# A change to a kernel

A Trainium2 kernel in raw Bass. Each change is traced through the code before it is run; then its result is given, and at the end why.

## The inputs

From the reference program:

~~~python
kernel_name = 'mk_decoder_postln_d1_seqx_r8_83a17e'
~~~

The reference program's inputs, by name, type and shape:

~~~text
x: float32 [16, 128, 128]
ctx_1024: float32 [16, 128, 128]
L0_attn_Wq: float32 [128, 128]
L0_attn_Wk: float32 [128, 128]
L0_attn_Wv: float32 [128, 128]
L0_attn_Wb: float32 [128, 4]
L0_attn_wq_conv: float32 [128, 4]
L0_attn_wk_conv: float32 [128, 4]
L0_attn_wv_conv: float32 [128, 4]
L0_attn_fir_long: float32 [4, 32, 64]
L0_attn_fir_short: float32 [4, 32, 5]
L0_attn_Wg1: float32 [144, 128]
L0_attn_bg1: float32 [128]
L0_attn_Wg2: float32 [128, 4]
L0_attn_bg2: float32 [4]
L0_attn_logit_temp: float32 [1]
L0_attn_conv_res_logit: float32 [4]
L0_attn_Wres: float32 [128, 4]
L0_attn_bres: float32 [4]
L0_attn_Wog1: float32 [136, 64]
L0_attn_bog1: float32 [64]
L0_attn_Wog2: float32 [64, 1]
L0_attn_bog2: float32 [1]
L0_attn_norm_w: float32 [32]
L0_attn_Wo: float32 [128, 128]
L0_xattn_Wq: float32 [128, 128]
L0_xattn_Wk: float32 [128, 128]
L0_xattn_Wv: float32 [128, 128]
L0_ffn_Wg: float32 [128, 8]
L0_ffn_W1: float32 [8, 128, 256]
L0_ffn_b1: float32 [8, 256]
L0_ffn_W2: float32 [8, 256, 128]
L0_ffn_b2: float32 [8, 128]
~~~

## The kernel

This version passes the check below. Parts that the changes do not touch are left out, as marked.

~~~python
from contextlib import ExitStack
import concourse.bass as bass
from concourse import mybir
F32 = mybir.dt.float32
I32 = mybir.dt.int32
ALU = mybir.AluOpType
ACT = mybir.ActivationFunctionType
AX = mybir.AxisListType
B, L, D = 16, 128, 128
H, DH = 4, 32
G = 4
NG = B // G
N = G * L
NP = B * H
GP = G * H
CH = 32
NC = L // CH
E, HID = 8, 256
NQKV = 3 * D
TAPS = 4
LONG, SHORT = 64, 5
PAD = SHORT - 1
EPS = 1e-5
FLOOR = 0.02
RSQRT_GUESS = float(0x5F3759DF)
WB = {}
# ... lines 27 to 31 left out
WB_N = _at
RB = {}
# ... lines 34 to 37 left out
RB_N = _at
CB = {}
# ... lines 40 to 43 left out
CB_N = _at
def decoder_kernel(nc, x, ctx_in, wbundle, rbundle, cbundle, ws, wog2, taps_long, w1, w2, b2, tables, decay,
                   blocks_dram, inverse_dram, out):
    stack = ExitStack()
    with stack:
        def sb(name, shape, dt=F32):
            return stack.enter_context(nc.sbuf_tensor(name, shape, dt))
        def sem(name):
            return stack.enter_context(nc.semaphore(name))
# ... lines 53 to 74 left out
        def w_of(name):
            a, b = WB[name]
            return wb[:, a:b]
        def r_of(name):
            a, b = RB[name]
            return rb[:, a:b]
        def c_of(name, i=0):
            a, _ = CB[name]
            return cb[:, a + i:a + i + 1]
# ... lines 84 to 112 left out
        sumq = sb("sumq", [128, NP])
        sm1 = sb("sm1", [128, NP])
        sm2 = sb("sm2", [128, NP])
        st_all = sb("st_all", [128, B, 16])
        old = [[toep[:, :, :, :].rearrange("p a b c -> p (a b c)"), 0, 2 * 16 * L],
               [as_t[:, :, :, :].rearrange("p a b c -> p (a b c)"), 0, NP * 2 * L],
               [early[:, :], 0, 3 * NP * CH]]
        def over(n, parts=128):
            for region in old:
                memory, a, size = region
                if a + n <= size:
                    region[1] += n
                    return memory[0:parts, a:a + n]
            raise AssertionError("no room")
        def over3(b, c, parts=128):
            return over(b * c, parts).rearrange("p (b c) -> p b c", b=b)
        xa = over3(G, D)
        xa_c = over3(G, L)
        c_g = over3(G, D)
        c_c = over3(G, L)
        vh = over3(G, D)
        kr = over3(G, L)
        kt = over3(G, L)
        assert [region[1] > 0 for region in old] == [True, False, False]
        old[0][1] = 2 * 16 * L
        st = over3(G, 32)
        st2 = over3(G, 32)
        st_c = over(N, 32)
        st2_c = over(N, 32)
        h1 = over(N)
        h2 = over(N, 64)
        lg = over3(G, 4)
        pe4 = over3(G, 4)
        pw = over3(G, 4)
        red = over(G)
# ... lines 148 to 166 left out
        score = over3(G, E)
        sct = over(N, E)
        hid = over(2 * 2 * N).rearrange("p (s k n) -> p s k n", s=2, k=2)
        acc = over3(G, D)
        fin = over3(G, D)
        ps = [stack.enter_context(nc.psum_tensor(f"bank{i}", [128, 512], F32)) for i in range(8)]
        def bank(i, b=G):
            return ps[i][:, :].rearrange("p (b c) -> p b c", b=b)
        w_in = sem("w_in")
        w_late = sem("w_late")
        x_in = sem("x_in")
        toep_in = [sem("toep_in0"), sem("toep_in1")]
        blocks_out = sem("blocks_out")
        blocks_in = sem("blocks_in")
        inverse_out = sem("inverse_out")
        inverse_in = sem("inverse_in")
        xa_in = sem("xa_in")
        ctx_loaded = sem("ctx_loaded")
        stored = sem("stored")
        dve_step = sem("dve_step")
        pool_step = sem("pool_step")
        act_step = sem("act_step")
        names = ("ident_ready pool_const act_const dve_const "
                 "vrev_ps vrev_kept xt_ps xc_ready proj_ready proj_free silu_ready zsum_ready tanh_ready sq_ready k_ready kb_ready "
                 "vb_ready v_kept q_ps q_c kh_ps kh_cready kb_ps kb_c gram_ps gram_kept "
                 "solved fir_ps fir_kept a_ps r_ready d_ps u_ready o_ps delta_ready "
                 "xat_ps xac_ready vt_ps vc_ready short_ps short_ready ssq_ready sums_ready stats_ready st_ready st2v_ready st_ps "
                 "stc_ready h1_ps h1_ready logit_ps lmax_ready exp_ready o_ready osq_ready ostats_ready st2_ps "
                 "st2c_ready h2_ps h2_ready z_ps og_tanh on_ready ont_ps onc_ready wo_ps x1_ready "
                 "ct_ps cc_ready vh_ps vh_ready k_rot_ps kr_ready x1t_ps x1c_ready qx_ps qr_ready sc_ps sct_ready "
                 "att_ps x2_ready "
                 "x2t_ps x2c_ready route_ps rmax_ready rexp_ready score_ready scoret_ps scoret_ready "
                 "binit_ps hid_ps hid_ready y_ps y_added fin_ready").split()
        s = {n: sem(n) for n in names}
        CREDITS = {
            "pe": {"proj_ready": 1, "q_ps": 1, "kh_ps": 1, "kb_ps": 1, "gram_ps": 1,
                   "z_ps": 1, "st_ps": 1, "st2_ps": 1, "y_ps": 2},
            "act": {"kb_c": 1, "proj_free": 2, "onc_ready": 1, "hid_ready": 2},
            "dve": {"vb_ready": 1, "gram_kept": H, "x1_ready": 1, "x2_ready": 1, "ostats_ready": 1, "y_added": 2,
                    "fin_ready": 1},
            "pool": {"v_kept": 1},
        }
        credit = {n: k for of in CREDITS.values() for n, k in of.items()}
        def give_credits(eng, who):
            for n, k in CREDITS[who].items():
                eng.sem_inc(s[n], k)
        settled = {who: sem("settled_" + who) for who in ("act", "dve")}
        def settle(eng, who):
            eng.sem_inc(settled[who], 1)
        block = stack.enter_context(nc.Block())
        EARLY_LOADS, LATE_LOADS = 4, 8
        @block.sync
        def _(sp):
            sp.sem_inc(stored, 16)
            def every_partition(source, a, n):
                return bass.AP(tensor=source.tensor, offset=a, ap=[[0, 128], [1, n]])
            sp.dma_start(x_g[:, :, :], x[0:G].rearrange("b t c -> t b c")).then_inc(x_in, 16)
            for dst, source in ((wb[:, :], wbundle),
                                (rb[:, :], every_partition(rbundle, 0, RB_N)),
                                (wtap[:, :, :].rearrange("p t n -> p (t n)"),
                                 every_partition(rbundle, RB_N, TAPS * NQKV)),
                                (cb[:, :], cbundle)):
                sp.dma_start(dst, source).then_inc(w_in, 16)
            for dst, source in ((ws_sb[:, :], ws), (wog2_sb[:, :], wog2),
                                (tab[:, :, :], tables), (decay_sb[:, :], decay), (b2_sb[:, :], b2),
                                (w1_sb[:, :, :], w1.rearrange("e d h -> d e h")),
                                (w2_sb[:, :, 0, :], w2[:, 0:128, :].rearrange("e h d -> h e d")),
                                (w2_sb[:, :, 1, :], w2[:, 128:256, :].rearrange("e h d -> h e d"))):
                sp.dma_start(dst, source).then_inc(w_late, 16)
            with sp.Fori(1, NG) as g:
                sp.wait_ge(s["xt_ps"], g)
                sp.dma_start(x_g[:, :, :], x[bass.ds(g * G, G)].rearrange("b t c -> t b c")).then_inc(x_in, 16)
            for g in range(NG):
                sp.wait_ge(s["gram_kept"], 2 * H * (g + 1) + credit["gram_kept"])
                for n in range(NC):
                    rows = slice(CH * n, CH * n + CH)
                    sp.dma_start(blocks_dram[GP * g:GP * g + GP, n].rearrange("r j i -> j r i"),
                                 as_t[rows, GP * g:GP * g + GP, 0, rows]).then_inc(blocks_out, 16)
            sp.wait_ge(blocks_out, 16 * NG * NC)
            sp.wait_ge(s["v_kept"], NG + credit["v_kept"])
            sp.wait_ge(s["vb_ready"], NG + credit["vb_ready"])
            sp.dma_start(blk[:, :, :, :].rearrange("p a j i -> p (a j i)"),
                         blocks_dram.rearrange("r n j i -> (r n j i)").rearrange("(p m) -> p m", p=128)
                         ).then_inc(blocks_in, 16)
            sp.wait_ge(s["solved"], 1)
            sp.dma_start(inverse_dram.rearrange("r n j i -> (r n j i)").rearrange("(p m) -> p m", p=128),
                         inv[:, :, :, :].rearrange("p a j i -> p (a j i)")).then_inc(inverse_out, 16)
            sp.wait_ge(inverse_out, 16)
            for n in range(NC):
                rows = slice(CH * n, CH * n + CH)
                sp.dma_start(inv_t[rows, :, :], inverse_dram[:, n].rearrange("r j i -> j r i")).then_inc(inverse_in, 16)
            sp.wait_ge(s["fir_ps"], D // 16)
            sp.dma_start(xa, x[0:G].rearrange("b t c -> t b c")).then_inc(xa_in, 16)
            sp.dma_start(c_g, ctx_in[0:G].rearrange("b t c -> t b c")).then_inc(ctx_loaded, 16)
            def load_x(g):
                sp.wait_ge(s["x1_ready"], g + credit["x1_ready"])
                sp.dma_start(xa, x[bass.ds(g * G, G)].rearrange("b t c -> t b c")).then_inc(xa_in, 16)
            def load_ctx(g):
                sp.wait_ge(s["ct_ps"], g)
                sp.dma_start(c_g, ctx_in[bass.ds(g * G, G)].rearrange("b t c -> t b c")).then_inc(ctx_loaded, 16)
            def store(g):
                sp.wait_ge(s["fin_ready"], g + 1 + credit["fin_ready"])
                sp.dma_start(out[bass.ds(g * G, G)].rearrange("b t c -> t b c"), fin).then_inc(stored, 16)
            load_ctx(1)
            load_x(1)
            with sp.Fori(2, NG) as g:
                load_ctx(g)
                load_x(g)
                store(g - 2)
            store(NG - 2)
            store(NG - 1)
            sp.wait_ge(stored, 16 * (NG + 1))
        @block.gpsimd
        def _(pool):
            give_credits(pool, "pool")
            pool.memset(ident[:, :], 0.0).then_inc(pool_step, 1)
            pool.memset(masks[:, :, :], 1.0).then_inc(pool_step, 1)
            pool.memset(tie[:, :, :, :], 1.0).then_inc(pool_step, 1)
            pool.memset(xc_pad[:, :, :], 0.0).then_inc(pool_step, 1)
            pool.memset(vc_pad[:, :, :], 0.0).then_inc(pool_step, 1)
            pool.memset(kh_c[:, :, :, :], 0.0).then_inc(pool_step, 1)
            pool.memset(inv[:, :, :, :], 0.0).then_inc(pool_step, 1)
            for k, scale in enumerate((1 / D, 1 / (H * DH * DH), 1 / D, 1 / H)):
                pool.memset(stat_scale[:, :].rearrange("p (a k) -> p a k", k=4)[:, :, k], scale).then_inc(pool_step, 1)
# ... lines 291 to 306 left out
            with pool.Fori(0, NG) as g:
                pool.wait_ge(s["silu_ready"], (g + 1) * G)
                pool.tensor_copy(src[:, bass.ds(g * G, G), 3, :], qkv_g[:, :, 2 * D:3 * D]).then_inc(s["v_kept"], 1)
            pool.wait_ge(s["delta_ready"], NG)
            pool.memset(st, 0.0).then_inc(pool_step, 1)
# ... lines 312 to 314 left out
            with pool.Fori(0, NG) as g:
                pool.wait_ge(s["st_ps"], g + credit["st_ps"])
                pool.tensor_copy(st[:, :, 0:16], st_all[:, bass.ds(g * G, G), :]).then_inc(s["st_ready"], 1)
                pool.wait_ge(s["st2_ps"], g + credit["st2_ps"])
                pool.tensor_copy(st2[:, :, 4:8], st_all[:, bass.ds(g * G, G), 12:16]).then_inc(s["st2v_ready"], 1)
        @block.tensor
        def _(pe):
            give_credits(pe, "pe")
            def transposes(dst, source, rows=128):
                for b in range(G):
                    last = pe.transpose(ps[dst][0:rows, b * L:(b + 1) * L], source[:, b, :], ident[:, :])
                return last
# ... lines 327 to 372 left out
                    pe.wait_ge(s["vc_ready"], g)
                    if g >= 3:
                        pe.wait_ge(s["short_ready"], g - 2)
                    for b in range(G):
                        for k in range(SHORT):
                            last = pe.matmul(bank(2 + (g - 1) % 2)[:, b, :], v_columns[(g - 1) % 2][:, b, k:k + L],
                                             diag_short[:, k, :], start=(k == 0), stop=(k == SHORT - 1))
                    last.then_inc(s["short_ps"], 1)
            for k in range(D // 16):
                pe.wait_ge(toep_in[k % 2], 16 * (k // 2 + 1))
                if k == 4:
                    pe.wait_ge(s["short_ready"], NG)
                for c in range(16):
                    last = pe.matmul(ps[k // 2][:, (k % 2 * 16 + c) * B:(k % 2 * 16 + c + 1) * B],
                                     toep[:, k % 2, c, :], src[:, :, 2, k * 16 + c], start=True, stop=True)
                last.then_inc(s["fir_ps"], 1)
            def xat(g):
                pe.wait_ge(xa_in, 16 * (g + 1))
                pe.wait_ge(s["onc_ready"], g + credit["onc_ready"])
                transposes(0, xa).then_inc(s["xat_ps"], 1)
            def source_gate(g):
                pe.wait_ge(s["xac_ready"], g + 1)
                pe.wait_ge(s["x1_ready"], g + credit["x1_ready"])
                pe.matmul(ps[1][:, :], w_of("g1"), xa_c.rearrange("p b t -> p (b t)"), start=True, stop=False)
                pe.wait_ge(s["st_ready"], g + 1)
                transposes(0, st, 32).then_inc(s["st_ps"], 1)
                pe.wait_ge(s["stc_ready"], g + 1)
                pe.matmul(ps[1][:, :], ws_sb[:, 0:D], st_c, start=False, stop=True).then_inc(s["h1_ps"], 1)
            def source_logits(g):
                pe.wait_ge(s["h1_ready"], g + 1)
                for b in range(G):
                    last = pe.matmul(ps[0][:, b * 4:b * 4 + 4], h1[:, b * L:(b + 1) * L], w_of("g2"),
                                     start=True, stop=True)
                last.then_inc(s["logit_ps"], 1)
                pe.matmul(ps[1][0:64, :], w_of("og1"), xa_c.rearrange("p b t -> p (b t)"), start=True, stop=False)
            def output_gate(g):
                pe.wait_ge(s["ostats_ready"], g + 1 + credit["ostats_ready"])
                pe.wait_ge(s["st2v_ready"], g + 1)
                transposes(0, st2, 32).then_inc(s["st2_ps"], 1)
                pe.wait_ge(s["st2c_ready"], g + 1)
                pe.matmul(ps[1][0:64, :], ws_sb[:, D:D + 64], st2_c, start=False, stop=True).then_inc(s["h2_ps"], 1)
            def output_z(g):
                pe.wait_ge(s["h2_ready"], g + 1)
                for b in range(G):
                    last = pe.matmul(ps[0][:, b:b + 1], h2[:, b * L:(b + 1) * L], wog2_sb[:, :], start=True, stop=True)
                last.then_inc(s["z_ps"], 1)
            def ont(g):
                pe.wait_ge(s["on_ready"], g + 1)
                transposes(0, on_g).then_inc(s["ont_ps"], 1)
            def wo(g):
                pe.wait_ge(s["onc_ready"], g + 1 + credit["onc_ready"])
                for b in range(G):
                    last = pe.matmul(bank(1)[:, b, :], on_c[:, b, :], wo_n[:, :], start=True, stop=True)
                last.then_inc(s["wo_ps"], 1)
            def ct(g):
                pe.wait_ge(ctx_loaded, 16 * (g + 1))
                pe.wait_ge(s["x2_ready"], g + credit["x2_ready"])
                transposes(2, c_g).then_inc(s["ct_ps"], 1)
            def values(g):
                pe.wait_ge(s["cc_ready"], g + 1)
                for b in range(G):
                    last = pe.matmul(bank(2)[:, b, :], c_c[:, b, :], w_of("xv"), start=True, stop=True)
                last.then_inc(s["vh_ps"], 1)
            def keys(g):
                pe.wait_ge(s["vh_ready"], g + 1)
                pe.matmul(ps[2][:, :], w_of("xk"), c_c.rearrange("p b t -> p (b t)"), start=True, stop=True)
                pe.matmul(ps[3][:, :], w_of("xkr"), c_c.rearrange("p b t -> p (b t)"),
                          start=True, stop=True).then_inc(s["k_rot_ps"], 1)
            def x1t(g):
                pe.wait_ge(s["x1_ready"], g + 1 + credit["x1_ready"])
                pe.wait_ge(s["kr_ready"], g + 1)
                transposes(2, x1).then_inc(s["x1t_ps"], 1)
            def queries(g):
                pe.wait_ge(s["x1c_ready"], g + 1)
                pe.matmul(ps[2][:, :], w_of("xq"), x1_c.rearrange("p b t -> p (b t)"), start=True, stop=True)
                pe.matmul(ps[3][:, :], w_of("xqr"), x1_c.rearrange("p b t -> p (b t)"),
                          start=True, stop=True).then_inc(s["qx_ps"], 1)
            def scores(g):
                pe.wait_ge(s["qr_ready"], g + 1)
                for b in range(G):
                    last = pe.matmul(bank(3)[:, b, :], kr[:, b, :], qr[:, b, :], start=True, stop=True)
                last.then_inc(s["sc_ps"], 1)
            def attend(g):
                pe.wait_ge(s["sct_ready"], g + 1)
                for b in range(G):
                    last = pe.matmul(bank(2)[:, b, :], sc_t[:, b, :], vh[:, b, :], start=True, stop=True)
                last.then_inc(s["att_ps"], 1)
            def x2t(g):
                pe.wait_ge(s["x2_ready"], g + 1 + credit["x2_ready"])
                transposes(3, x2).then_inc(s["x2t_ps"], 1)
            def route(g):
                pe.wait_ge(s["x2c_ready"], g + 1)
                for b in range(G):
                    last = pe.matmul(ps[3][:, b * E:(b + 1) * E], x2_c[:, b, :], w_of("route"), start=True, stop=True)
                last.then_inc(s["route_ps"], 1)
            def second_biases(g):
                pe.wait_ge(s["score_ready"], g + 1)
                for b in range(G):
                    last = pe.transpose(ps[3][0:E, b * L:(b + 1) * L], score[:, b, :], ident[:, :])
                last.then_inc(s["scoret_ps"], 1)
                pe.wait_ge(s["scoret_ready"], g + 1)
                for b in range(G):
                    last = pe.matmul(bank(3)[:, b, :], sct[:, b * L:(b + 1) * L], b2_sb[:, :], start=True, stop=True)
                last.then_inc(s["binit_ps"], 1)
            def hidden(g, e):
                for half in range(2):
                    pe.wait_ge(s["hid_ready"], g * 2 * E + 2 * e + half - 1 + credit["hid_ready"])
                    pe.matmul(ps[4 + half][:, :], w1_sb[:, e, half * 128:half * 128 + 128],
                              x2_c.rearrange("p b t -> p (b t)"), start=True, stop=True).then_inc(s["hid_ps"], 1)
            def result(g, e):
                pe.wait_ge(s["hid_ready"], g * 2 * E + 2 * e + 2 + credit["hid_ready"])
                pe.wait_ge(s["y_added"], g * E + e - 1 + credit["y_added"])
                for b in range(G):
                    for half in range(2):
                        last = pe.matmul(bank(6 + e % 2)[:, b, :], hid[:, e % 2, half, b * L:(b + 1) * L],
                                         w2_sb[:, e, half, :], start=(half == 0), stop=(half == 1))
                last.then_inc(s["y_ps"], 1)
            pe.wait_ge(inverse_in, 16 * NC)
            pe.wait_ge(s["gram_kept"], 2 * H * NG + credit["gram_kept"])
# ... lines 492 to 514 left out
            ct(0)
            xat(0)
            values(0)
            keys(0)
            for g in range(NG):
                pe.wait_ge(s["u_ready"], (NC - 1) * NG + g + 1)
                if g < 2:
                    pe.wait_ge(s["r_ready"], (NC - 1) * NG)
                else:
                    pe.wait_ge(s["delta_ready"], g - 1)
                for r in range(GP):
                    last = pe.matmul(ps[4 + g % 2][:, r * DH:(r + 1) * DH], as_t[:, GP * g + r, 1, :],
                                     u[:, GP * g + r, :], start=True, stop=True)
                last.then_inc(s["o_ps"], 1)
            pe.wait_ge(s["delta_ready"], NG)
            source_gate(0)
            source_logits(0)
            output_gate(0)
            output_z(0)
            ont(0)
            wo(0)
            def step(g, experts_left):
                p, q = g - 1, g - 2
                x1t(p)
                if experts_left:
                    result(q, 5)
                queries(p)
                xat(g)
                if experts_left:
                    hidden(q, 7)
                source_gate(g)
                if experts_left:
                    result(q, 6)
                scores(p)
                source_logits(g)
                attend(p)
                if experts_left:
                    result(q, 7)
                x2t(p)
                route(p)
                hidden(p, 0)
                hidden(p, 1)
                result(p, 0)
                second_biases(p)
                ct(g)
                hidden(p, 2)
                result(p, 1)
                output_gate(g)
                hidden(p, 3)
                values(g)
                result(p, 2)
                output_z(g)
                hidden(p, 4)
                keys(g)
                result(p, 3)
                ont(g)
                hidden(p, 5)
                wo(g)
                result(p, 4)
                hidden(p, 6)
            step(1, False)
            with pe.Fori(2, NG) as g:
                step(g, True)
            p, q = NG - 1, NG - 2
            x1t(p)
            result(q, 5)
            queries(p)
            hidden(q, 7)
            result(q, 6)
            scores(p)
            attend(p)
            result(q, 7)
            x2t(p)
            route(p)
            hidden(p, 0)
            hidden(p, 1)
            result(p, 0)
            second_biases(p)
            for e in range(2, E):
                hidden(p, e)
                result(p, e - 1)
            result(p, E - 1)
        @block.scalar
        def _(act):
            give_credits(act, "act")
            def toeplitz(k):
                source = bass.AP(tensor=taps_long.tensor, offset=k * 16 * (2 * L - 1),
                                 ap=[[1, 128], [2 * L - 1, 16], [1, L]])
                act.dma_start(toep[:, k % 2, :, :], source).then_inc(toep_in[k % 2], 16)
# ... lines 604 to 614 left out
            act.wait_ge(act_step, 5)
            act.sem_inc(s["act_const"], 1)
            act.wait_ge(pool_step, 13)
            with act.Fori(0, NG) as g:
# ... lines 619 to 639 left out
                settle(act, "act")
                act.activation(src[:, bass.ds(g * G, G), 2, :], bank(3), ACT.Copy).then_inc(s["vrev_kept"], 1)
                act.wait_ge(s["kh_ps"], v + credit["kh_ps"])
                for h in range(H):
# ... lines 644 to 649 left out
            def x_columns(g):
                act.wait_ge(s["xat_ps"], g + 1)
                act.wait_ge(s["z_ps"], g + credit["z_ps"])
                act.activation(xa_c, bank(0), ACT.Copy).then_inc(s["xac_ready"], 1)
            def source_gate(g):
                act.wait_ge(s["st_ps"], g + 1 + credit["st_ps"])
                act.activation(st_c, ps[0][0:32, :], ACT.Copy).then_inc(s["stc_ready"], 1)
                act.wait_ge(s["h1_ps"], g + 1)
                act.activation(h1, ps[1][:, :], ACT.Gelu, bias=c_of("bg1")).then_inc(s["h1_ready"], 1)
            def source_exp(g):
                act.wait_ge(s["lmax_ready"], g + 1)
                act.activation(pe4, lg, ACT.Exp).then_inc(s["exp_ready"], 1)
            def square_mixture(g):
                act.wait_ge(s["o_ready"], g + 1)
                act.activation(sq_g[:, 0:G, :], o_g, ACT.Square).then_inc(s["osq_ready"], 1)
            def output_gate(g):
                act.wait_ge(s["st2_ps"], g + 1 + credit["st2_ps"])
                act.activation(st2_c, ps[0][0:32, :], ACT.Copy).then_inc(s["st2c_ready"], 1)
                act.wait_ge(s["h2_ps"], g + 1)
                act.activation(h2, ps[1][0:64, :], ACT.Gelu, bias=cb[0:64, CB["bog1"][0]:CB["bog1"][1]]
                               ).then_inc(s["h2_ready"], 1)
            def output_tanh(g):
                act.wait_ge(s["z_ps"], g + 1 + credit["z_ps"])
                act.activation(og, ps[0][:, 0:G], ACT.Tanh, scale=0.5, bias=half_bog2[:, :]).then_inc(s["og_tanh"], 1)
            def on_columns(g):
                act.wait_ge(s["ont_ps"], g + 1)
                act.activation(on_c, bank(0), ACT.Copy).then_inc(s["onc_ready"], 1)
            def ctx_columns(g):
                act.wait_ge(s["ct_ps"], g + 1)
                act.activation(c_c, bank(2), ACT.Copy).then_inc(s["cc_ready"], 1)
            def keep_values(g):
                act.wait_ge(s["vh_ps"], g + 1)
                act.activation(vh, bank(2), ACT.Copy).then_inc(s["vh_ready"], 1)
            def x1_columns(g):
                act.wait_ge(s["x1t_ps"], g + 1)
                act.activation(x1_c, bank(2), ACT.Copy).then_inc(s["x1c_ready"], 1)
            def x2_columns(g):
                act.wait_ge(s["x2t_ps"], g + 1)
                act.activation(x2_c, bank(3), ACT.Copy).then_inc(s["x2c_ready"], 1)
            def route_exp(g):
                act.wait_ge(s["rmax_ready"], g + 1)
                act.activation(score, ex, ACT.Exp).then_inc(s["rexp_ready"], 1)
            def score_columns(g):
                act.wait_ge(s["scoret_ps"], g + 1)
                act.activation(sct, ps[3][0:E, :], ACT.Copy).then_inc(s["scoret_ready"], 1)
            def hidden(g, e):
                for half in range(2):
                    act.wait_ge(s["hid_ps"], g * 2 * E + 2 * e + half + 1)
                    if half == 0:
                        act.wait_ge(s["y_ps"], g * E + e - 1 + credit["y_ps"])
                    act.activation(hid[:, e % 2, half, :], ps[4 + half][:, :], ACT.Relu,
                                   bias=c_of("b1", 2 * e + half)).then_inc(s["hid_ready"], 1)
            act.wait_ge(s["v_kept"], NG + credit["v_kept"])
            act.wait_ge(s["k_ready"], NG)
# ... lines 704 to 737 left out
            x_columns(0)
            keep_values(0)
            for g in range(NG):
                act.wait_ge(s["delta_ready"], g + 1)
                if g == 0:
                    act.wait_ge(s["sums_ready"], 3)
                rows = slice(g * G, g * G + G)
                act.activation(sq_g[:, rows, :], src[:, rows, 2, :], ACT.Square).then_inc(s["ssq_ready"], 1)
            source_gate(0)
            source_exp(0)
            square_mixture(0)
            output_gate(0)
            output_tanh(0)
            on_columns(0)
            def step(g, experts_left):
                p, q = g - 1, g - 2
                x1_columns(p)
                x_columns(g)
                if experts_left:
                    hidden(q, 7)
                source_gate(g)
                source_exp(g)
                x2_columns(p)
                route_exp(p)
                square_mixture(g)
                hidden(p, 0)
                hidden(p, 1)
                score_columns(p)
                ctx_columns(g)
                hidden(p, 2)
                output_gate(g)
                hidden(p, 3)
                keep_values(g)
                output_tanh(g)
                hidden(p, 4)
                on_columns(g)
                hidden(p, 5)
                hidden(p, 6)
            step(1, False)
            with act.Fori(2, NG) as g:
                step(g, True)
            p, q = NG - 1, NG - 2
            x1_columns(p)
            hidden(q, 7)
            x2_columns(p)
            route_exp(p)
            hidden(p, 0)
            hidden(p, 1)
            score_columns(p)
            for e in range(2, E):
                hidden(p, e)
        @block.vector
        def _(dve):
            give_credits(dve, "dve")
            base = [0, 0]
            def own(ins):
                base[1] += 1
                ins.then_inc(dve_step, 1)
                dve.wait_ge(dve_step, base[0] + base[1])
            def rsqrt(y, a, n):
                t = nt1[:, 0:n]
                own(dve.tensor_scalar(y.bitcast(I32), a.bitcast(I32), -0.5, RSQRT_GUESS, ALU.mult, ALU.add))
                for i in range(3):
                    own(dve.tensor_tensor(out=t, in0=y, in1=y, op=ALU.mult))
                    own(dve.scalar_tensor_tensor(out=t, in0=t, scalar=-0.5, in1=a, op0=ALU.mult, op1=ALU.mult))
                    own(dve.scalar_tensor_tensor(out=y, in0=t, scalar=1.5, in1=y, op0=ALU.add, op1=ALU.mult))
            def wide(a, m):
                return a.unsqueeze(len(a.shape)).broadcast_to(list(a.shape) + [m])
            def mid(a, m):
                return a.unsqueeze(1).broadcast_to([a.shape[0], m, a.shape[1]])
# ... lines 808 to 820 left out
            own(dve.tensor_scalar(bg2_t[:, :, :], mid(r_of("bg2"), G), temp[:, 4:5], None, ALU.mult))
            dve.sem_inc(s["dve_const"], 1)
            dve.wait_ge(s["pool_const"], 5)
            PROJ_STEPS = 13
            start = base[1]
            with dve.Fori(0, NG) as g:
                base[0], base[1] = start + g * PROJ_STEPS, 0
                seqs = bass.ds(g * G, G)
                dve.wait_ge(s["proj_free"], G * (g + 1) + credit["proj_free"])
                dve.tensor_tensor(out=gtmp[:, :, :], in0=graw[:, :, :], in1=mid(r_of("gate_bias"), G),
# ... lines 831 to 854 left out
                for r in range(2):
                    for h in range(H):
                        dve.wait_ge(s["gram_ps"], g * 2 * H + r * H + h + 1 + credit["gram_ps"])
                        dve.tensor_tensor(out=rows_of[:, bass.ds(g * G + 2 * r, 2), h, :], in0=bank(4 + h, 2),
                                          in1=mid(masks[:, :, :].rearrange("p k t -> p (k t)"), 2),
                                          op=ALU.mult).then_inc(s["gram_kept"], 1)
            assert base[1] == PROJ_STEPS, base[1]
            base[0], base[1] = 0, start + NG * PROJ_STEPS
            def layernorm(y, dst, done):
                for b in range(G):
                    last = dve.bn_stats(out=bn6[:, b, :], in_=y[:, b, :])
                own(last)
                settle(dve, "dve")
                for b in range(G):
                    last = dve.bn_aggr(out=mv[:, b, :], in_=bn6[:, b, :])
                own(last)
                own(dve.tensor_scalar(sm1[:, 0:G], mv[:, :, 1], EPS, None, ALU.add))
                rsqrt(sm2[:, 0:G], sm1[:, 0:G], G)
                for b in range(G):
                    last = dve.tensor_scalar(dst[:, b, :], y[:, b, :], mv[:, b, 0:1], sm2[:, b:b + 1],
                                             ALU.subtract, ALU.mult)
                last.then_inc(s[done], 1)
            def head_sums(xs, squares, to, n):
                settle(dve, "dve")
                own(dve.tensor_reduce(out=sumx[:, 0:n * H], in_=xs.rearrange("p n (h d) -> p (n h) d", h=H),
                                      axis=AX.X, op=ALU.add))
                own(dve.tensor_reduce(out=sumq[:, 0:n * H], in_=squares.rearrange("p n (h d) -> p (n h) d", h=H),
                                      axis=AX.X, op=ALU.add))
                settle(dve, "dve")
                dve.tensor_reduce(out=to(2), in_=xs, axis=AX.X, op=ALU.add, apply_absolute_value=True)
                dve.tensor_reduce(out=to(0), in_=sumx[:, 0:n * H].rearrange("p (n h) -> p n h", h=H),
                                  axis=AX.X, op=ALU.add)
            def head_moments(to, n):
                own(dve.tensor_tensor(out=sm1[:, 0:n * H], in0=sumx[:, 0:n * H], in1=sumx[:, 0:n * H], op=ALU.mult))
                own(dve.scalar_tensor_tensor(out=sm1[:, 0:n * H], in0=sumq[:, 0:n * H], scalar=float(DH),
                                             in1=sm1[:, 0:n * H], op0=ALU.mult, op1=ALU.subtract))
                dve.tensor_reduce(out=to(1), in_=sm1[:, 0:n * H].rearrange("p (n h) -> p n h", h=H),
                                  axis=AX.X, op=ALU.add)
                own(dve.tensor_scalar(sm2[:, 0:n * H], sumq[:, 0:n * H], 1e-30, None, ALU.max))
                rsqrt(nt2[:, 0:n * H], sm2[:, 0:n * H], n * H)
                own(dve.tensor_tensor(out=sm2[:, 0:n * H], in0=sumq[:, 0:n * H], in1=nt2[:, 0:n * H], op=ALU.mult))
                own(dve.tensor_reduce(out=to(3), in_=sm2[:, 0:n * H].rearrange("p (n h) -> p n h", h=H),
                                      axis=AX.X, op=ALU.add))
            def by_head(a):
                return a.rearrange("p b (h d) -> p b h d", h=H)
# ... lines 900 to 912 left out
            def source_moments(k):
                head_moments(lambda i: st_all[:, :, 4 * k + i], B)
                own(dve.tensor_tensor(out=st_all[:, :, 4 * k:4 * k + 4], in0=st_all[:, :, 4 * k:4 * k + 4],
                                      in1=mid(stat_scale[:, 0:4], B), op=ALU.mult))
                dve.sem_inc(s["stats_ready"], 1)
            def source_logits(g):
                dve.wait_ge(s["logit_ps"], g + 1)
                own(dve.scalar_tensor_tensor(out=lg, in0=ps[0][:, 0:16].rearrange("p (b k) -> p b k", b=G),
                                             scalar=temp[:, 4:5], in1=bg2_t[:, :, :], op0=ALU.mult, op1=ALU.add))
                own(dve.tensor_reduce(out=red, in_=lg, axis=AX.X, op=ALU.max))
                dve.tensor_tensor(out=lg, in0=lg, in1=wide(red, 4), op=ALU.subtract).then_inc(s["lmax_ready"], 1)
            def source_weights(g):
                seqs = bass.ds(g * G, G)
                dve.wait_ge(s["exp_ready"], g + 1)
                own(dve.tensor_reduce(out=red, in_=pe4, axis=AX.X, op=ALU.add))
                own(dve.reciprocal(red, red))
                own(dve.tensor_tensor(out=pw, in0=pe4, in1=wide(red, 4), op=ALU.mult))
                own(dve.tensor_scalar(pw, pw, FLOOR, None, ALU.max))
                own(dve.tensor_reduce(out=red, in_=pw, axis=AX.X, op=ALU.add))
                own(dve.reciprocal(red, red))
                own(dve.tensor_tensor(out=pw, in0=pw, in1=wide(red, 4), op=ALU.mult))
                own(dve.tensor_tensor(out=w0, in0=gates[:, seqs, H:2 * H], in1=mid(static_g[:, :], G), op=ALU.mult))
                own(dve.tensor_tensor(out=w0, in0=w0, in1=wide(pw[:, :, 0], H), op=ALU.add))
            def mixture(g):
                seqs = bass.ds(g * G, G)
                own(dve.tensor_tensor(out=by_head(o_g), in0=by_head(src[:, seqs, 0, :]), in1=wide(w0, DH),
                                      op=ALU.mult))
                for k in range(1, 4):
                    for b in range(G):
                        last = dve.scalar_tensor_tensor(
                            out=o_g[:, b, :], in0=src[:, bass.ds(g * G + b, 1), k, :].rearrange("p a c -> p (a c)"),
                            scalar=pw[:, b, k:k + 1], in1=o_g[:, b, :], op0=ALU.mult, op1=ALU.add)
                    if k < 3:
# ... lines 946 to 948 left out
            def mixture_stats(g):
                dve.wait_ge(s["osq_ready"], g + 1)
                dve.wait_ge(s["o_ready"], g + 1)
                dve.wait_ge(s["st2_ps"], g + credit["st2_ps"])
                head_sums(o_g, sq_g[:, 0:G, :], lambda k: st2[:, :, k], G)
                head_moments(lambda k: st2[:, :, k], G)
                dve.tensor_tensor(out=st2[:, :, 0:4], in0=st2[:, :, 0:4], in1=mid(stat_scale[:, 0:4], G),
                                  op=ALU.mult).then_inc(s["ostats_ready"], 1)
            def gated(g):
                dve.wait_ge(s["og_tanh"], g + 1)
                own(dve.tensor_scalar(og, og, 0.5, 0.5, ALU.mult, ALU.add))
                own(dve.tensor_tensor(out=sm1[:, 0:G], in0=og, in1=og, op=ALU.mult))
                own(dve.tensor_tensor(out=ogr, in0=sumq[:, 0:G * H].rearrange("p (b h) -> p b h", b=G),
                                      in1=wide(sm1[:, 0:G], H), op=ALU.mult))
                own(dve.tensor_scalar(ogr, ogr, 1.0 / DH, EPS, ALU.mult, ALU.add))
                rsqrt(sm2[:, 0:G * H], ogr.rearrange("p b h -> p (b h)"), G * H)
                own(dve.tensor_tensor(out=ogr, in0=sm2[:, 0:G * H].rearrange("p (b h) -> p b h", b=G),
                                      in1=wide(og, H), op=ALU.mult))
                dve.tensor_tensor(out=by_head(on_g), in0=by_head(o_g), in1=wide(ogr, DH), op=ALU.mult
                                  ).then_inc(s["on_ready"], 1)
            def x1_norm(g):
                dve.wait_ge(s["wo_ps"], g + 1)
                own(dve.tensor_tensor(out=y_g, in0=bank(1), in1=xa, op=ALU.add))
                layernorm(y_g, x1, "x1_ready")
            def rotate_keys(g):
                dve.wait_ge(s["k_rot_ps"], g + 1)
                own(dve.tensor_tensor(out=kt, in0=bank(3), in1=mid(tab[:, 3, :], G), op=ALU.mult))
                own(dve.tensor_tensor(out=kr, in0=bank(2), in1=mid(tab[:, 2, :], G), op=ALU.mult))
                dve.tensor_tensor(out=kr, in0=kr, in1=kt, op=ALU.add).then_inc(s["kr_ready"], 1)
            def rotate_queries(g):
                dve.wait_ge(s["qx_ps"], g + 1)
                own(dve.tensor_tensor(out=qt, in0=bank(3), in1=mid(tab[:, 1, :], G), op=ALU.mult))
                own(dve.tensor_tensor(out=qr, in0=bank(2), in1=mid(tab[:, 0, :], G), op=ALU.mult))
                dve.tensor_tensor(out=qr, in0=qr, in1=qt, op=ALU.add).then_inc(s["qr_ready"], 1)
            def decay_scores(g):
                dve.wait_ge(s["sc_ps"], g + 1)
                dve.tensor_tensor(out=sc_t, in0=bank(3), in1=mid(decay_sb[:, :], G), op=ALU.mult
                                  ).then_inc(s["sct_ready"], 1)
            def x2_norm(g):
                dve.wait_ge(s["att_ps"], g + 1)
                dve.wait_ge(s["x1_ready"], g + 1 + credit["x1_ready"])
                own(dve.tensor_tensor(out=y_g, in0=bank(2), in1=x1, op=ALU.add))
                layernorm(y_g, x2, "x2_ready")
            def route_max(g):
                dve.wait_ge(s["route_ps"], g + 1)
                logits = ps[3][:, 0:G * E].rearrange("p (b e) -> p b e", b=G)
                own(dve.tensor_reduce(out=red, in_=logits, axis=AX.X, op=ALU.max))
                dve.tensor_tensor(out=ex, in0=logits, in1=wide(red, E), op=ALU.subtract
                                  ).then_inc(s["rmax_ready"], 1)
            def choose(g):
                dve.wait_ge(s["rexp_ready"], g + 1)
                for k, op in enumerate((ALU.is_ge, ALU.is_gt)):
                    own(dve.tensor_tensor(out=cmp_[:, :, :, k, :], in0=score.unsqueeze(2).broadcast_to([128, G, E, E]),
                                          in1=wide(score, E), op=op))
                for k in range(2):
                    own(dve.tensor_tensor(out=cmp_[:, :, :, k, :], in0=cmp_[:, :, :, k, :],
                                          in1=tie[:, k, :, :].unsqueeze(1).broadcast_to([128, G, E, E]), op=ALU.mult))
                own(dve.tensor_reduce(out=rank, in_=cmp_.rearrange("p b i k j -> p (b i) (k j)"), axis=AX.X,
                                      op=ALU.add))
                own(dve.scalar_tensor_tensor(out=ex, in0=rank, scalar=2.0, in1=score, op0=ALU.is_lt, op1=ALU.mult))
                own(dve.tensor_reduce(out=red, in_=ex, axis=AX.X, op=ALU.add))
                own(dve.reciprocal(red, red))
                dve.tensor_tensor(out=score, in0=ex, in1=wide(red, E), op=ALU.mult).then_inc(s["score_ready"], 1)
            def start_sum(g):
                dve.wait_ge(s["x2_ready"], g + 1 + credit["x2_ready"])
                dve.wait_ge(s["binit_ps"], g + 1)
                dve.wait_ge(s["fin_ready"], g + credit["fin_ready"])
                own(dve.tensor_tensor(out=acc, in0=bank(3), in1=x2, op=ALU.add))
                dve.wait_ge(s["score_ready"], g + 1)
            def add(g, e):
                dve.wait_ge(s["y_ps"], g * E + e + 1 + credit["y_ps"])
                for b in range(G):
                    last = dve.scalar_tensor_tensor(out=acc[:, b, :], in0=bank(6 + e % 2)[:, b, :],
                                                    scalar=score[:, b, e:e + 1], in1=acc[:, b, :],
                                                    op0=ALU.mult, op1=ALU.add)
                last.then_inc(s["y_added"], 1)
                dve.wait_ge(s["y_added"], g * E + e + 1 + credit["y_added"])
            def finish(g):
                dve.wait_ge(stored, 16 * (g + 1))
                layernorm(acc, fin, "fin_ready")
            source_sums(3, 0, B, 1)
            dve.sem_inc(s["sums_ready"], 1)
            source_moments(3)
            dve.wait_ge(blocks_in, 16)
            for j in range(CH - 1):
                n = CH - 1 - j
# ... lines 1035 to 1037 left out
                own(dve.tensor_tensor(out=inv[:, :, 0:j + 1, j + 1:], in0=inv[:, :, 0:j + 1, j + 1:], in1=p,
                                      op=ALU.subtract))
            dve.sem_inc(s["solved"], 1)
            source_sums(0, 0, B, 2)
            dve.sem_inc(s["sums_ready"], 1)
            source_moments(0)
            for n in range(1, NC):
# ... lines 1045 to 1051 left out
            source_sums(1, 0, B, 3)
            dve.sem_inc(s["sums_ready"], 1)
            source_moments(1)
            rotate_keys(0)
            dve.wait_ge(s["fir_ps"], D // 16)
            for g in range(NG):
# ... lines 1058 to 1065 left out
            source_moments(2)
            dve.wait_ge(pool_step, 15)
            dve.wait_ge(w_late, 16 * LATE_LOADS)
            source_logits(0)
            source_weights(0)
            mixture(0)
            mixture_stats(0)
            gated(0)
            x1_norm(0)
            def step(g, experts_left):
                p, q = g - 1, g - 2
                if experts_left:
                    add(q, 4)
                rotate_queries(p)
                if experts_left:
                    add(q, 5)
                source_logits(g)
                source_weights(g)
                decay_scores(p)
                if experts_left:
                    add(q, 6)
                x2_norm(p)
                if experts_left:
                    add(q, 7)
                mixture(g)
                route_max(p)
                choose(p)
                mixture_stats(g)
                if experts_left:
                    finish(q)
                start_sum(p)
                add(p, 0)
                add(p, 1)
                gated(g)
                add(p, 2)
                rotate_keys(g)
                add(p, 3)
                x1_norm(g)
            step(1, False)
            MIX_STEPS = 101
            start = base[1]
            with dve.Fori(2, NG) as g:
                base[0], base[1] = start + (g - 2) * MIX_STEPS, 0
                step(g, True)
            assert base[1] == MIX_STEPS, base[1]
            base[0], base[1] = 0, start + (NG - 2) * MIX_STEPS
            p, q = NG - 1, NG - 2
            add(q, 4)
            rotate_queries(p)
            add(q, 5)
            decay_scores(p)
            add(q, 6)
            x2_norm(p)
# ... lines 1119 to 1126 left out
def xpos_tables():
# ... lines 1128 to 1134 left out
    sign = np.tile(np.array([-1.0, 1.0]), half)
# ... lines 1136 to 1139 left out
def decay_table():
    import numpy as np
    diff = np.arange(L)[None, :] - np.arange(L)[:, None]
    return np.where(diff >= 0, 0.96875 ** np.maximum(diff, 0), 0.0).astype(np.float32)
def kernel(**inputs):
# ... lines 1145 to 1157 left out
    col = [w["bg1"][:, None], np.concatenate([w["bog1"], np.zeros(D - D // 2, np.float32)])[:, None],
           np.tile(w["norm_w"], H)[:, None], w["fir_short"].reshape(D, SHORT),
# ... lines 1160 to 1173 left out
    args = [nc.dram_tensor(k, v.shape, mybir.dt.from_np(v.dtype), kind="ExternalInput").ap()
            for k, v in arrays.items()]
    args += [nc.dram_tensor(k, (NP, NC, CH, CH), F32, kind="Internal").ap() for k in ("blocks", "inverses")]
    out = nc.dram_tensor("result", (B, L, D), F32, kind="ExternalOutput").ap()
# ... lines 1178 to 1181 left out
~~~

## The check

Each version is built for the chip and then run in the instruction-level simulator with its race detector on. The run must end, and the outputs must be finite and agree with the reference within bounds. A version can fail by a data race, a semaphore race, a deadlock, NaN or inf, wrong values, a read of memory that it has not written, or a refusal by the build. The simulator fills memory that was never written with NaN and refuses most reads of bytes that still belong to an earlier tile.

## Change 1, to the kernel above

~~~diff
--- before.py
+++ after.py
@@ -127,6 +127,7 @@
         def over3(b, c, parts=128):
             return over(b * c, parts).rearrange("p (b c) -> p b c", b=b)
         xa = over3(G, D)
+        xt = over3(G, D)
         xa_c = over3(G, L)
         c_g = over3(G, D)
         c_c = over3(G, L)
@@ -181,6 +182,7 @@
         inverse_out = sem("inverse_out")
         inverse_in = sem("inverse_in")
         xa_in = sem("xa_in")
+        xt_in = sem("xt_in")
         ctx_loaded = sem("ctx_loaded")
         stored = sem("stored")
         dve_step = sem("dve_step")
@@ -196,14 +198,14 @@
                  "ct_ps cc_ready vh_ps vh_ready k_rot_ps kr_ready x1t_ps x1c_ready qx_ps qr_ready sc_ps sct_ready "
                  "att_ps x2_ready "
                  "x2t_ps x2c_ready route_ps rmax_ready rexp_ready score_ready scoret_ps scoret_ready "
-                 "binit_ps hid_ps hid_ready y_ps y_added fin_ready").split()
+                 "binit_ps hid_ps hid_ready y_ps sum_started y_added fin_ready").split()
         s = {n: sem(n) for n in names}
         CREDITS = {
             "pe": {"proj_ready": 1, "q_ps": 1, "kh_ps": 1, "kb_ps": 1, "gram_ps": 1,
                    "z_ps": 1, "st_ps": 1, "st2_ps": 1, "y_ps": 2},
             "act": {"kb_c": 1, "proj_free": 2, "onc_ready": 1, "hid_ready": 2},
             "dve": {"vb_ready": 1, "gram_kept": H, "x1_ready": 1, "x2_ready": 1, "ostats_ready": 1, "y_added": 2,
-                    "fin_ready": 1},
+                    "fin_ready": 1, "sum_started": 1},
             "pool": {"v_kept": 1},
         }
         credit = {n: k for of in CREDITS.values() for n, k in of.items()}
@@ -256,8 +258,12 @@
                 rows = slice(CH * n, CH * n + CH)
                 sp.dma_start(inv_t[rows, :, :], inverse_dram[:, n].rearrange("r j i -> j r i")).then_inc(inverse_in, 16)
             sp.wait_ge(s["fir_ps"], D // 16)
+            sp.dma_start(xt, x[0:G].rearrange("b t c -> t b c")).then_inc(xt_in, 16)
             sp.dma_start(xa, x[0:G].rearrange("b t c -> t b c")).then_inc(xa_in, 16)
             sp.dma_start(c_g, ctx_in[0:G].rearrange("b t c -> t b c")).then_inc(ctx_loaded, 16)
+            def load_xt(g):
+                sp.wait_ge(s["xat_ps"], g)
+                sp.dma_start(xt, x[bass.ds(g * G, G)].rearrange("b t c -> t b c")).then_inc(xt_in, 16)
             def load_x(g):
                 sp.wait_ge(s["x1_ready"], g + credit["x1_ready"])
                 sp.dma_start(xa, x[bass.ds(g * G, G)].rearrange("b t c -> t b c")).then_inc(xa_in, 16)
@@ -268,8 +274,10 @@
                 sp.wait_ge(s["fin_ready"], g + 1 + credit["fin_ready"])
                 sp.dma_start(out[bass.ds(g * G, G)].rearrange("b t c -> t b c"), fin).then_inc(stored, 16)
             load_ctx(1)
+            load_xt(1)
             load_x(1)
             with sp.Fori(2, NG) as g:
+                load_xt(g)
                 load_ctx(g)
                 load_x(g)
                 store(g - 2)
@@ -387,9 +395,9 @@
                                      toep[:, k % 2, c, :], src[:, :, 2, k * 16 + c], start=True, stop=True)
                 last.then_inc(s["fir_ps"], 1)
             def xat(g):
-                pe.wait_ge(xa_in, 16 * (g + 1))
+                pe.wait_ge(xt_in, 16 * (g + 1))
                 pe.wait_ge(s["onc_ready"], g + credit["onc_ready"])
-                transposes(0, xa).then_inc(s["xat_ps"], 1)
+                transposes(0, xt).then_inc(s["xat_ps"], 1)
             def source_gate(g):
                 pe.wait_ge(s["xac_ready"], g + 1)
                 pe.wait_ge(s["x1_ready"], g + credit["x1_ready"])
@@ -435,6 +443,7 @@
                 last.then_inc(s["vh_ps"], 1)
             def keys(g):
                 pe.wait_ge(s["vh_ready"], g + 1)
+                pe.wait_ge(s["sum_started"], g + credit["sum_started"])
                 pe.matmul(ps[2][:, :], w_of("xk"), c_c.rearrange("p b t -> p (b t)"), start=True, stop=True)
                 pe.matmul(ps[3][:, :], w_of("xkr"), c_c.rearrange("p b t -> p (b t)"),
                           start=True, stop=True).then_inc(s["k_rot_ps"], 1)
@@ -536,17 +545,17 @@
             def step(g, experts_left):
                 p, q = g - 1, g - 2
                 x1t(p)
+                xat(g)
+                queries(p)
+                source_gate(g)
                 if experts_left:
                     result(q, 5)
-                queries(p)
-                xat(g)
+                source_logits(g)
                 if experts_left:
                     hidden(q, 7)
-                source_gate(g)
+                scores(p)
                 if experts_left:
                     result(q, 6)
-                scores(p)
-                source_logits(g)
                 attend(p)
                 if experts_left:
                     result(q, 7)
@@ -558,14 +567,14 @@
                 second_biases(p)
                 ct(g)
                 hidden(p, 2)
+                values(g)
                 result(p, 1)
                 output_gate(g)
                 hidden(p, 3)
-                values(g)
+                keys(g)
+                output_z(g)
                 result(p, 2)
-                output_z(g)
                 hidden(p, 4)
-                keys(g)
                 result(p, 3)
                 ont(g)
                 hidden(p, 5)
@@ -577,11 +586,11 @@
                 step(g, True)
             p, q = NG - 1, NG - 2
             x1t(p)
+            queries(p)
             result(q, 5)
-            queries(p)
             hidden(q, 7)
+            scores(p)
             result(q, 6)
-            scores(p)
             attend(p)
             result(q, 7)
             x2t(p)
@@ -753,9 +762,9 @@
                 p, q = g - 1, g - 2
                 x1_columns(p)
                 x_columns(g)
+                source_gate(g)
                 if experts_left:
                     hidden(q, 7)
-                source_gate(g)
                 source_exp(g)
                 x2_columns(p)
                 route_exp(p)
@@ -765,9 +774,9 @@
                 score_columns(p)
                 ctx_columns(g)
                 hidden(p, 2)
+                keep_values(g)
                 output_gate(g)
                 hidden(p, 3)
-                keep_values(g)
                 output_tanh(g)
                 hidden(p, 4)
                 on_columns(g)
@@ -968,6 +977,7 @@
                                   ).then_inc(s["on_ready"], 1)
             def x1_norm(g):
                 dve.wait_ge(s["wo_ps"], g + 1)
+                dve.wait_ge(xa_in, 16 * (g + 1))
                 own(dve.tensor_tensor(out=y_g, in0=bank(1), in1=xa, op=ALU.add))
                 layernorm(y_g, x1, "x1_ready")
             def rotate_keys(g):
@@ -1014,6 +1024,7 @@
                 dve.wait_ge(s["binit_ps"], g + 1)
                 dve.wait_ge(s["fin_ready"], g + credit["fin_ready"])
                 own(dve.tensor_tensor(out=acc, in0=bank(3), in1=x2, op=ALU.add))
+                dve.sem_inc(s["sum_started"], 1)
                 dve.wait_ge(s["score_ready"], g + 1)
             def add(g, e):
                 dve.wait_ge(s["y_ps"], g * E + e + 1 + credit["y_ps"])
@@ -1080,8 +1091,8 @@
                 if experts_left:
                     add(q, 5)
                 source_logits(g)
+                decay_scores(p)
                 source_weights(g)
-                decay_scores(p)
                 if experts_left:
                     add(q, 6)
                 x2_norm(p)
@@ -1096,9 +1107,9 @@
                 start_sum(p)
                 add(p, 0)
                 add(p, 1)
+                rotate_keys(g)
                 gated(g)
                 add(p, 2)
-                rotate_keys(g)
                 add(p, 3)
                 x1_norm(g)
             step(1, False)
~~~

### Trace

1. The hunks, in order.
 - New SBUF view `xt = over3(G, D)`, placed between `xa` and `xa_c` in the reused regions.
 - New semaphore `xt_in`.
 - New name `sum_started`, with DVE credit 1.
 - SP: first load of `xt`, a `load_xt(g)` helper, and its calls before `load_x(1)` and at the top of the `Fori`.
 - PE `xat`: waits `xt_in` and transposes `xt` into bank 0.
 - PE `keys`: extra wait on `sum_started` before banks 2 and 3.
 - PE `step`: `xat`, `source_gate`, `source_logits` and `scores` move ahead of the expert work; `values`, `keys` and `output_z` move earlier. The PE tail is reordered too.
 - ACT `step`: `source_gate` before `hidden(q, 7)`, `keep_values` before `output_gate`.
 - DVE: `x1_norm` waits `xa_in`; `start_sum` increments `sum_started`; `decay_scores` goes before `source_weights`; `rotate_keys` goes before `gated`.

2. Space. The toep region holds `2 * 16 * L` = 4096 elements. Eight views of 512 now go there: `xa, xt, xa_c, c_g, c_c, vh, kr, kt`. The last starts at 3584 and ends at 4096, and the test is `a + n <= size`, so it fits exactly. The assertion `[True, False, False]` still holds, and `old[0][1] = 2 * 16 * L` sets the value already reached. Later views keep their places, and no SBUF is added.

3. Could a shifted view be written while toep is still in use? `xt`, `xa` and `c_g` load after `sp.wait_ge(s["fir_ps"], D // 16)`, that is, after the last toep matmul. `xa_c`, `c_c`, `vh`, `kr` and `kt` are written after PE results that depend on those loads. The last toep read precedes all of them.

4. `xt` over the groups. The first load raises `xt_in` to 16, and `xat(0)` waits 16. `load_xt(1)` waits `xat_ps >= 1`, which the last transpose of `xat(0)` gives on completion. The Trainium skill's TensorE page says MATMULs complete in program order, so all four transposes have then read `xt`. `load_xt(2)` waits 2, and `load_xt(3)` waits 3. Only one load is ever in flight on `xt_in`, so partial increments cannot mix. `xat(3)` waits 64, and four loads supply it.

5. `xa` now has one printed reader, `x1_norm`. It waits `xa_in` 16*(g+1) itself, replacing the wait that used to reach it through PE. `load_x(g)` waits `x1_ready >= g + 1`, so the add reading `xa` for g-1 is complete. That protects the overwrite.

6. Does SP hang with the new order? Before the loop: `ct_ps >= 1`, `xat_ps >= 1`, then `x1_ready >= 2`, all produced by the prologue. For g=2 the waits are `xat_ps >= 2`, `ct_ps >= 2`, `x1_ready >= 3`, all given in step 1; then `store(0)` waits for `finish(0)` in DVE step 2. That finish needs `stored >= 16`, the initial credit. By then `xt`, context and `xa` of group 2 are already issued. At g=3, `load_xt(3)` comes after `store(0)`, whose `finish(0)` precedes `x1_norm(2)` on DVE. `finish(1)` needs `stored >= 32`, from `store(0)`. No cycle goes through SP.

7. Bank 3 at the earlier `keys(g)`. The second biases of p are read from bank 3 by `start_sum(p)`. `keys(g)` formerly followed `result(p, 2)`, whose `y_added` wait implied `add(p, 0)`; that cover has gone. The new wait is `sum_started >= g + 1`: one credit plus `start_sum(0)` to `start_sum(g-1)`. For g=0 it is 1, for g=1 it is 2, for g=3 it is 4. The increment is a sequencer instruction, which by the skill's PSUM page is not a completion signal by itself. Here it follows `own(...)`, whose `dve.wait_ge(dve_step, ...)` waits for the reading add to complete. Bank 3 is free when `keys` writes it.

8. Banks 0 and 1 at the earlier `xat` and `source_gate`. `xat(g)` waits `onc_ready >= g + 1`, so ACT has read `ont(p)`. `source_gate(g)` waits `xac_ready` before its bank 0 transposes and `x1_ready >= g + 1` before bank 1, after DVE read `wo(p)`. `source_logits(g)` waits `h1_ready`, so bank 1 is read before the `og1` group begins. Nothing writes bank 1 until `output_gate(g)` ends that group.

9. Bank 2. `x1t(p)` waits `kr_ready`; `queries(p)` waits `x1c_ready`; `attend(p)` follows `sct_ready`, hence `rotate_queries`. `ct(g)` waits `x2_ready >= g + 1`, `values(g)` waits `cc_ready`, `keys(g)` waits `vh_ready`. The overwrites of `vh` and `kr` follow PE results issued after `attend(p)` and `scores(p)`.

10. First half of step 2 (p=1, q=0), for a cross-engine cycle. ACT does `x1_columns(1)`, `x_columns(2)`, `source_gate(2)`, `hidden(0, 7)`. PE supplies `x1t`, `xat`, `st_ps`, `h1_ps` in that order, then `result(0, 5)`, `source_logits(2)`, `hidden(0, 7)`. `result(0, 5)` needs hidden 5 (ACT, step 1) and `add(0, 3)` (DVE, step 1). ACT's `hidden(0, 7)` needs six results, already issued on PE. DVE goes `add(0, 4)`, `rotate_queries(1)`, `add(0, 5)`, `source_logits(2)`, `decay_scores(1)`; PE issues the logits before `scores(1)`. `source_weights(2)` needs `source_exp`, after ACT's `hidden(0, 7)`, which waits for nothing later. `result(0, 6)` needs `add(0, 4)`. All inputs are behind, never ahead.

11. Second half. PE: `ct(2), hidden(1,2), values(2), result(1,1), output_gate(2), hidden(1,3), keys(2), output_z(2), result(1,2)`. ACT: `ctx_columns, hidden(1,2), keep_values, output_gate, hidden(1,3), output_tanh`. These match. ACT's `hidden(1, 3)` needs results 0 and 1, both earlier on PE. DVE at `rotate_keys(2)` has done `add(1, 1)` and `start_sum(1)`, and `keys(2)` needs only the latter. `gated(2)` needs `og_tanh`, whose `output_z` precedes `result(1, 2)`. `result(1, 3)` needs `add(1, 1)`; `result(1, 4)` needs `add(1, 2)`, after `gated`. `ont` and `wo` need `gated` and `on_columns`. This closes as well.

12. Scratch on DVE. `decay_scores` ends without `own`; `source_weights` touches `red`, `pe4`, `pw`, `w0`, not `sc_t`. The unawaited `lg` subtraction reads `red`, but `source_weights` waits `exp_ready`, which follows `lmax_ready`. `rotate_keys` uses only `kt`, `kr`, banks 2 and 3 and `tab`, so the `sumq` needed by `gated` survives. Placement of `sc_t` and `qt` is left out; `sc_ps` already orders `decay_scores` behind the last `qt` read.

13. Step counts and tail. No `own` is added, so `MIX_STEPS` = 101 still matches. In the PE tail `result(q, 5)` precedes `scores(p)`, and DVE does `add(q, 5)` before `decay_scores(p)`. ACT's `hidden(q, 7)` needs only earlier results. Step 1, with the expert calls absent, keeps the same order.

14. Weighing. No fault stands in the printed lines. The riskiest new access is `keys(g)` overwriting bank 3 ahead of `result(p, 2)`, closed by `pe.wait_ge(s["sum_started"], g + credit["sum_started"])`. The forecast is that the version passes, with the left-out lines as the remaining doubt.

Verdict before the run: it passes the check (chance of passing: 91 in 100).

### Result

The version passed the check.

## Why change 1 passed

A near version failed with a data race:

~~~text
PsumBankConflict: PSUM bank conflict (core 0): PE WRITE(bank3) and the earlier DVE READ(bank3) both use PSUM bank 3, partitions 0-31, and nothing orders them: the earlier instruction is DVE instruction #464 and engine PE is only synchronized with DVE instructions through #463.
Prior Instruction I-3256 : DVE TensorTensor wait:S[fin_ready]>=1 out=[dt.float32@as_t_set+11224:[[16384, 128], [1, 512]]] in=[dt.float32@bank3_set:[[512, 128], [1, 512]], dt.float32@as_t_set+7032:[[16384, 128], [1, 512]]] op=AluOpType.add  update:S[dve_step]++1
[cut]
~~~

From that version to this one:

~~~diff
--- before.py
+++ after.py
@@ -199,5 +199,5 @@
                  "att_ps x2_ready "
                  "x2t_ps x2c_ready route_ps rmax_ready rexp_ready score_ready scoret_ps scoret_ready "
-                 "binit_ps hid_ps hid_ready y_ps y_added fin_ready").split()
+                 "binit_ps hid_ps hid_ready y_ps sum_started y_added fin_ready").split()
         s = {n: sem(n) for n in names}
         CREDITS = {
@@ -206,5 +206,5 @@
             "act": {"kb_c": 1, "proj_free": 2, "onc_ready": 1, "hid_ready": 2},
             "dve": {"vb_ready": 1, "gram_kept": H, "x1_ready": 1, "x2_ready": 1, "ostats_ready": 1, "y_added": 2,
-                    "fin_ready": 1},
+                    "fin_ready": 1, "sum_started": 1},
             "pool": {"v_kept": 1},
         }
@@ -444,4 +444,5 @@
             def keys(g):
                 pe.wait_ge(s["vh_ready"], g + 1)
+                pe.wait_ge(s["sum_started"], g + credit["sum_started"])
                 pe.matmul(ps[2][:, :], w_of("xk"), c_c.rearrange("p b t -> p (b t)"), start=True, stop=True)
                 pe.matmul(ps[3][:, :], w_of("xkr"), c_c.rearrange("p b t -> p (b t)"),
@@ -1024,4 +1025,5 @@
                 dve.wait_ge(s["fin_ready"], g + credit["fin_ready"])
                 own(dve.tensor_tensor(out=acc, in0=bank(3), in1=x2, op=ALU.add))
+                dve.sem_inc(s["sum_started"], 1)
                 dve.wait_ge(s["score_ready"], g + 1)
             def add(g, e):
~~~

The weakest place is bank 3 at the earlier `keys(g)`. Its `ps[3]` matmul overwrites the second biases, which `start_sum(p)` reads with `in0=bank(3)`.

In the kernel before the change, `keys(g)` stood behind `result(p, 2)`. That waits `y_added` for `g * E + e - 1 + credit`, which for p=0 is 3: two credits plus `add(0, 0)`, which follows `start_sum(0)` on the Vector queue. Now the last result ahead of it is `result(p, 1)`, and for p=0 its value of 2 is met by the credits alone.

The near version lacks `sum_started`, and its message shows the gap. Vector instruction #464 is an add with `wait:S[fin_ready]>=1`, so it is `start_sum(0)`, and the PE write is likely the `xkr` matmul of `keys(1)`. PE was ordered only through #463, likely the `ostats_ready` multiply that `output_gate(1)` waits for.

Here `keys(1)` waits for 2: one credit and one `dve.sem_inc(s["sum_started"], 1)`. That increment follows `own(...)`, whose wait on `dve_step` holds it until the add has completed.

The deciding rule comes from the message and the PSUM page: two engines must not be on one bank and quadrant unordered. On the chip: not run.

The trace in hindsight. The forecast was right. Step 7 decided it: it found that `result(p, 2)` no longer covers bank 3, and closed that with the new wait and the completed `own(...)`. None of the trace's steps is false. The recounts agree: eight views of 512 fill 4096, `xat(3)` waits 64, `keys(3)` waits 4, `result(1, 3)` needs `add(1, 1)`, and `hidden(0, 7)` on the Scalar engine needs six results. Step 12 leaned on the left-out placement of `sc_t` and `qt` and said so; the pass settles that doubt for the simulator, and likewise the left-out parts named in step 14.

To carry over. When matmuls are moved earlier on PE, recount for each PSUM bank they write whether the wait that ordered the last reader still stands ahead of them, including one that did so only indirectly through another result's semaphore. A replacement increment must come after that read has completed.
